# A change to a kernel

A Trainium2 kernel in raw Bass. Each change is traced through the code before it is run; then its result is given, and at the end why.

## The reference

~~~python
import numpy as np
import jax
import jax.numpy as jnp
def _softmax(x, axis=-1):
    return jax.nn.softmax(x, axis=axis)
def _gelu(x):
    return jax.nn.gelu(x, approximate=True)
def _silu(x):
    return jax.nn.silu(x)
def _sigmoid(x):
    return jax.nn.sigmoid(x)
def _layernorm(x, axis=-1, eps=1e-05):
    m = jnp.mean(x, axis=axis, keepdims=True)
    v = jnp.var(x, axis=axis, keepdims=True)
    return (x - m) / jnp.sqrt(v + eps)
def _scatter_add(tgt, idx, src, axis=0):
    return tgt.at[idx].add(src)
def _segment_sum(src, seg, n):
    return jax.ops.segment_sum(src, seg, n)
kernel_name = 'mk_recurrent_d1_jaxref_r8_34bced'
def setup_inputs(seed: int=0):
    np.random.seed(seed)
    _w = jnp.asarray
    def _L0_attn_setup():
        import jax, jax.numpy as jnp
        import numpy as np
        HIDDEN = 256
        KEY = 256
        EPS = 1e-05
        key = jax.random.key(seed)
        k1, k2, k3 = jax.random.split(key, 3)
        B, S = (4, 256)
        x = jax.random.normal(k1, (B, S, HIDDEN), dtype=jnp.float32)
        bq = 1.0 / np.sqrt(HIDDEN)
        qkv = jax.random.uniform(k2, (HIDDEN, KEY * 3), minval=-bq, maxval=bq, dtype=jnp.float32)
        bo = 1.0 / np.sqrt(KEY)
        o_proj = jax.random.uniform(k3, (KEY, HIDDEN), minval=-bo, maxval=bo, dtype=jnp.float32)
        gamma = jnp.ones((HIDDEN,), dtype=jnp.float32)
        beta = jnp.zeros((HIDDEN,), dtype=jnp.float32)
        return {'x': x, 'qkv': qkv, 'o_proj': o_proj, 'gamma': gamma, 'beta': beta}
    _L0_attn_in = _L0_attn_setup()
    def _L0_ffn_setup():
        import jax, jax.numpy as jnp
        import numpy as np
        B, S, H = (2, 64, 256)
        E, I, K = (64, 176, 6)
        NS = 2
        SH_I = I * NS
        key = jax.random.key(seed)
        ks = jax.random.split(key, 6)
        s = 0.02
        return {'hidden_states': jax.random.normal(ks[0], (B, S, H), jnp.float32), 'gate_w': jax.random.normal(ks[1], (E, H), jnp.float32) * s, 'experts_w1': jax.random.normal(ks[2], (E, I, H), jnp.float32) * s, 'experts_w2': jax.random.normal(ks[3], (E, H, I), jnp.float32) * s, 'shared_gate_up': jax.random.normal(ks[4], (2 * SH_I, H), jnp.float32) * s, 'shared_down': jax.random.normal(ks[5], (H, SH_I), jnp.float32) * s}
    _L0_ffn_in = _L0_ffn_setup()
    _d = {'L0_attn_x': _L0_attn_in['x'], 'L0_attn_qkv': _L0_attn_in['qkv'], 'L0_attn_o_proj': _L0_attn_in['o_proj'], 'L0_attn_gamma': _L0_attn_in['gamma'], 'L0_attn_beta': _L0_attn_in['beta'], 'L0_ffn_gate_w': _L0_ffn_in['gate_w'], 'L0_ffn_experts_w1': _L0_ffn_in['experts_w1'], 'L0_ffn_experts_w2': _L0_ffn_in['experts_w2'], 'L0_ffn_shared_gate_up': _L0_ffn_in['shared_gate_up'], 'L0_ffn_shared_down': _L0_ffn_in['shared_down']}
    _x0 = _d['L0_attn_x']
    _d['L0_attn_x'] = jax.random.normal(jax.random.fold_in(jax.random.key(seed), 1), (8, 256, 256), dtype=_x0.dtype)
    del _x0
    return _d
def reference(L0_attn_x, L0_attn_qkv, L0_attn_o_proj, L0_attn_gamma, L0_attn_beta, L0_ffn_gate_w, L0_ffn_experts_w1, L0_ffn_experts_w2, L0_ffn_shared_gate_up, L0_ffn_shared_down):
    def _L0_attn_ref(x, qkv, o_proj, gamma, beta):
        import jax, jax.numpy as jnp
        import numpy as np
        HIDDEN = 256
        KEY = 256
        EPS = 1e-05
        residual = x
        mu = jnp.mean(x, axis=-1, keepdims=True)
        var = jnp.mean((x - mu) ** 2, axis=-1, keepdims=True)
        x_norm = (x - mu) / jnp.sqrt(var + EPS) * gamma + beta
        q = x_norm @ qkv[:, :KEY]
        k = x_norm @ qkv[:, KEY:2 * KEY]
        v = x_norm @ qkv[:, 2 * KEY:]
        scale = 1.0 / jnp.sqrt(jnp.float32(KEY))
        scores = jnp.einsum('bsk,btk->bst', q, k) * scale
        S_len = x.shape[1]
        causal = jnp.tril(jnp.ones((S_len, S_len), dtype=bool))
        scores = jnp.where(causal[None], scores, -jnp.inf)
        attn = jax.nn.softmax(scores, axis=-1)
        out = attn @ v
        out = out @ o_proj
        return out + residual
    def _L0_ffn_ref(hidden_states, gate_w, experts_w1, experts_w2, shared_gate_up, shared_down):
        import jax, jax.numpy as jnp
        import numpy as np
        B, S, H = (2, 64, 256)
        E, I, K = (64, 176, 6)
        NS = 2
        SH_I = I * NS
        orig_shape = hidden_states.shape
        x = hidden_states.reshape(-1, orig_shape[-1])
        router_logits = x @ gate_w.T
        probs = jax.nn.softmax(router_logits, axis=-1)
        topk_w, topk_idx = jax.lax.top_k(probs, K)
        topk_w = topk_w / jnp.sum(topk_w, axis=-1, keepdims=True)
        combine = jnp.sum(jax.nn.one_hot(topk_idx, E, dtype=x.dtype) * topk_w[..., None], axis=1)
        h = jax.nn.silu(jnp.einsum('th,eih->tei', x, experts_w1))
        y = jnp.einsum('tei,ehi->teh', h, experts_w2)
        routed_out = jnp.einsum('teh,te->th', y, combine)
        gu = x @ shared_gate_up.T
        g, u = jnp.split(gu, 2, axis=-1)
        shared_out = jax.nn.silu(g) * u @ shared_down.T
        return (routed_out + shared_out).reshape(orig_shape)
    x = L0_attn_x
    xn = _layernorm(x, axis=-1)
    s = _L0_attn_ref(xn, L0_attn_qkv, L0_attn_o_proj, L0_attn_gamma, L0_attn_beta)
    g = _silu(_L0_ffn_ref(xn, L0_ffn_gate_w, L0_ffn_experts_w1, L0_ffn_experts_w2, L0_ffn_shared_gate_up, L0_ffn_shared_down))
    x = x + s * g
    return x
_drawn_inputs = setup_inputs
def setup_inputs(seed=0):
    import zlib
    import numpy as np
    out = dict(_drawn_inputs(seed))
    spreads = {'L0_attn_gamma': (1.0, 0.6), 'L0_attn_beta': (0.0, 0.8)}
    factors = {'L0_attn_qkv': 8.0,
     'L0_attn_o_proj': 8.0,
     'L0_ffn_gate_w': 6.305,
     'L0_ffn_experts_w1': 5.911,
     'L0_ffn_experts_w2': 5.885,
     'L0_ffn_shared_gate_up': 5.643,
     'L0_ffn_shared_down': 5.642}
    for name, (base, spread) in spreads.items():
        noise = np.random.default_rng([zlib.crc32(name.encode()), seed]).standard_normal(out[name].shape)
        drawn = base * np.exp(spread * noise) if base else spread * noise
        out[name] = jnp.asarray(drawn.astype(out[name].dtype))
    for name, factor in factors.items():
        out[name] = (out[name] * factor).astype(out[name].dtype)
    return out
~~~

## The kernel

This version passes the check below. Parts that the changes do not touch are left out, as marked.

~~~python
from contextlib import ExitStack
import concourse.bass as bass
from concourse import mybir
F32 = mybir.dt.float32
F16 = mybir.dt.float16
BF16 = mybir.dt.bfloat16
I32 = mybir.dt.int32
U32 = mybir.dt.uint32
ALU = mybir.AluOpType
ACT = mybir.ActivationFunctionType
AX_X = mybir.AxisListType.X
P = 128
def gated_moe_attention(nc, x, qkv_t, o_proj, gamma_beta, gate_t, w1_t, w2_main, w2_rest,
                        shared_up_t, shared_down_t, out):
    T, H = x.shape
    E, _, HC, I = w1_t.shape
    NT = T // P
    NB = 8
    S = T // NB
# ... lines 20 to 23 left out
    SI = shared_down_t.shape[0]
    SC = (SI + P - 1) // P
    SW = [min(P, SI - m * P) for m in range(SC)]
    GROUPS, GT = 4, NT // 4
# ... lines 28 to 37 left out
    with ExitStack() as ctx:
        def sb(name, shape, dt=F32):
            return ctx.enter_context(nc.sbuf_tensor(name, [P] + shape, dt))
# ... lines 41 to 44 left out
        bank = [ctx.enter_context(nc.psum_tensor(f"bank{i}", [P, 512], F32)) for i in range(8)]
        ident = sb("ident", [P])
        before = sb("before", [P], BF16)
# ... lines 48 to 59 left out
        select_a = sb("select_a", [RA, RA], F16)
        gb = sb("gb", [2, HC])
# ... lines 62 to 72 stand in the diff
        stats = sb("stats", [GT, 6])
        stats2 = sb("stats2", [NT, 6])
# ... lines 75 to 113 left out
        mean_var2 = sb("mean_var2", [NT, 2])
        rstd2 = sb("rstd2", [NT])
# ... lines 116 to 121 stand in the diff
        idx_sb = [[sb(f"idx_sb{c}{i}", [2], U32) for i in range(2)] for c in range(2)]
        used = {0: 0, 1: 0}
        def room(which, n):
            space = (space_a, space_b)[which]
            start = used[which]
            used[which] = start + n
            assert used[which] <= NT * RA * E // 2
            return space[:, start:start + n]
        y_sb = [room(0, 4 * H).rearrange("p (i s d) -> p i s d", i=2, s=2) for _ in range(2)]
        xg = [[room(0, 2 * H).rearrange("p (s d) -> p s d", s=2) for _ in range(2)] for _ in range(2)]
        hid = [room(0, 3 * P) for _ in range(2)]
        th = [room(0, 3 * P) for _ in range(2)]
        xg_t = [room(0, HC * SLOTS).rearrange("p (c s) -> p c s", c=HC) for _ in range(2)]
        used[0] = 0
        yg = [room(0, 2 * K * H).rearrange("p (s k d) -> p s k d", s=2, k=K) for _ in range(2)]
        z_sb = room(0, 2 * H).rearrange("p (s d) -> p s d", s=2)
        z_t = room(0, HC * S).rearrange("p (c s) -> p c s", c=HC)
        g_t = room(0, HC * S).rearrange("p (c s) -> p c s", c=HC)
        vo = room(1, 2 * H).rearrange("p (s d) -> p s d", s=2)
# ... lines 141 to 149 stand in the diff
        gated = room(1, 2 * H)
        out_sb = [room(1, 2 * H) for _ in range(2)]
# ... lines 152 to 157 left out
        x_in = [sem(f"x_in{g}") for g in range(GROUPS)]
        qkv_in, o_in, gb_in, gate_in, up_in = sem("qkv_in"), sem("o_in"), sem("gb_in"), sem("gate_in"), sem("up_in")
        pool_const, dve_const = sem("pool_const"), sem("dve_const")
        const_ready = sem("const_ready")
        wqk_done, wqk_ready = sem("wqk_done"), sem("wqk_ready")
        ln_step, var_ready, rstd_step, rstd_ready = sem("ln_step"), sem("var_ready"), sem("rstd_step"), sem("rstd_ready")
        xn_ready, xn_stored = sem("xn_ready"), sem("xn_stored")
        xnt_done, xnt_ready = sem("xnt_done"), sem("xnt_ready")
# ... lines 166 to 170 left out
        own_step, spread_ready, spread_done, slots_ready = (sem(n) for n in ("own_step", "spread_ready", "spread_done", "slots_ready"))
# ... lines 172 to 178 left out
        round_stored, extra_clear = sem("round_stored"), sem("extra_clear")
        gathers_begun, stores_begun, hot_a_begun = sem("gathers_begun"), sem("stores_begun"), sem("hot_a_begun")
# ... lines 181 to 187 left out
        gu_done, tg_ready, hg_step, hs_ready = sem("gu_done"), sem("tg_ready"), sem("hg_step"), sem("hs_ready")
        down_done, down_read, routed_step, ffn_th_ready = sem("down_done"), sem("down_read"), sem("routed_step"), sem("ffn_th_ready")
# ... lines 190 to 194 left out
        def rounds(eng, experts, again):
            experts(0)
            eng.wait_ge(most_ready, 1)
            n = eng.value_load(most_int[0:1, 0:1], min_val=1, max_val=T)
            with eng.If(n > SLOTS):
                with eng.Fori(1, ROUNDS) as r:
                    with eng.If(n > r * SLOTS):
# ... lines 202 to 215 stand in the diff
                sp.dma_start(w1_sb[c][:], w1_t[bass.ds(2 * p, 2), :, :, :].rearrange("o p c i -> p o c i")).then_inc(w1_in[c], 16)
            def load_w2(p, c, np):
                for i in range(2):
                    sp.wait_ge(y_done[i], np)
                sp.dma_start(w2_sb[c][:], w2_main[bass.ds(2 * p, 2), :, :].rearrange("o p d -> p o d")).then_inc(w2_in[c], 16)
                rest = w2_rest[bass.ds(2 * p, 2), :, :].rearrange("o p d -> p o d")
                sp.dma_start(w2r_sb[c][0:IR, :, 0, :], rest).then_inc(w2_in[c], 16)
                sp.dma_start(w2r_sb[c][64:64 + IR, :, 1, :], rest).then_inc(w2_in[c], 16)
            def store_y(p, c, np):
                for i in range(2):
                    sp.wait_ge(y_ready[i], np)
                rows = y_rows[bass.ds(2 * p * SLOTS, 2 * SLOTS), :].rearrange("(o t p) d -> p o t d", o=2, p=P)
                sp.dma_start(rows, y_sb[c][:]).then_inc(y_stored[c], 16)
            def first_weights(r):
                sp.wait_ge(w2r_clear, 2)
# ... lines 231 to 233 left out
            def experts(r):
# ... lines 235 to 242 left out
                sp.wait_ge(xn_stored, 16 * GROUPS)
                for c in range(2):
                    sp.wait_ge(y_stored[c], 16 * (E // 4) * (r + 1))
                sp.sem_inc(round_stored, 1)
            def again(r):
                first_weights(r)
                sp.wait_ge(extra_done, NT * r)
                sp.sem_inc(stores_begun, 1)
                experts(r)
            for g in range(GROUPS):
# ... lines 253 to 262 stand in the diff
                for i in range(2):
                    sp.wait_ge(out_ready[i], j + 1)
                    sp.dma_start(out_tiles[:, bass.ds(2 * (2 * j + i), 2), :],
                                 out_sb[i].rearrange("p (s d) -> p s d", s=2)).then_inc(out_stored[i], 16)
            for i in range(2):
                sp.wait_ge(out_stored[i], 16 * (NB // 2))
            sp.wait_ge(xn_stored, 16 * GROUPS)
        @block.gpsimd
        def _(pool):
# ... lines 272 to 292 left out
            def rstd_of(g):
                ts = slice(g * GT, (g + 1) * GT)
                pool.wait_ge(var_ready, g + 1)
                pool.tensor_scalar(var_eps[:, ts], mean_var[:, ts, 1], EPS, None, ALU.add).then_inc(rstd_step, 1)
                pool.wait_ge(rstd_step, g + 1)
                pool.tensor_tensor(rstd[:, ts], var_eps[:, ts], minus_half[:, ts], ALU.pow).then_inc(rstd_ready, 1)
            def count_before(g):
                pool.wait_ge(chosen_ready, g + 1)
                for t in range(g * GT, (g + 1) * GT):
                    if t:
                        pool.wait_ge(before_step, t)
                    pool.tensor_tensor(chosen_before[:, t + 1, :], chosen_before[:, t, :], chosen[:, t, :],
                                       ALU.add).then_inc(before_step, 1)
            rstd_of(0)
            rstd_of(1)
# ... lines 308 to 316 stand in the diff
                pool.wait_ge(idx_ready[c][i], n + 1)
                pool.wait_ge(xg_t_done[c][i], n)
                pool.sem_inc(gathers_begun, 1)
                for h in range(2):
                    pool.indirect_dma_start(xg[c][i][:, h, :], None, xn_rows,
                                            bass.IndirectOffsetOnAxis(ap=idx_sb[c][i][:, h:h + 1], axis=0)).then_inc(xg_in[c][i], 16)
            def experts(r):
                pool.wait_ge(xn_stored, 16 * GROUPS)
                pool.wait_ge(slots_ready, r + 1)
                pool.sem_inc(gathers_begun, 1)
# ... lines 327 to 330 left out
            def gather_extra(r):
                with pool.Fori(0, NT) as t:
                    n = r * NT + t
                    pool.wait_ge(extra_in, K * 16 * n)
                    pool.tensor_copy(yi_sb[0][:, 0:1, :], y_row[:, bass.ds(t, 1), :]).then_inc(extra_idx_ready, 1)
# ... lines 336 to 338 left out
                    pool.sem_inc(gathers_begun, 1)
                    for k in range(K):
                        pool.indirect_dma_start(yg[0][:, 0, k, :], None, y_rows,
                                                bass.IndirectOffsetOnAxis(ap=yi_sb[0][:, 0, k:k + 1], axis=0)).then_inc(extra_in, 16)
# ... lines 343 to 347 left out
            pool.tensor_scalar(var_eps[:], mean_var2[:, :, 1], EPS, None, ALU.add).then_inc(rstd2_step, 1)
            pool.tensor_scalar(minus_mean2[:], mean_var2[:, :, 0], -1.0, None, ALU.mult).then_inc(rstd2_step, 1)
# ... lines 350 to 352 left out
            pool.tensor_tensor(shift2[:], minus_mean2[:], rstd2[:], ALU.mult).then_inc(shift2_ready, 1)
            pool.wait_ge(fin_done, 1)
            pool.wait_ge(rounds_done, 1)
            with pool.Fori(0, NB // 2) as j:
                for i in range(2):
                    pool.wait_ge(yg_in[i], 2 * K * 16 * j)
                    pool.tensor_copy(yi_sb[i][:], y_row[:, bass.ds(2 * (2 * j + i), 2), :]).then_inc(yi_ready[i], 1)
                    pool.wait_ge(yi_ready[i], j + 1)
                    pool.wait_ge(combined[i], j)
                    pool.sem_inc(gathers_begun, 1)
                    for s in range(2):
                        for k in range(K):
                            pool.indirect_dma_start(yg[i][:, s, k, :], None, y_rows,
                                                    bass.IndirectOffsetOnAxis(ap=yi_sb[i][:, s, k:k + 1], axis=0)).then_inc(yg_in[i], 16)
# ... lines 367 to 372 left out
        def _(act):
            act.dma_start(gate_sb[:], gate_t).then_inc(gate_in, 16)
# ... lines 375 to 380 stand in the diff
                               hot_b[:, bass.ds(t, 1), :, :, :].rearrange("p o g b e -> p (o g b e)"), ACT.Copy,
                               scale=token_no[:, bass.ds(t, 1)]).then_inc(hot_b_scaled, 1)
            for g in range(GROUPS):
                for u in range(2):
                    act.wait_ge(xnt_done, 2 * g + u + 1)
                    t = g * GT + 2 * u
# ... lines 387 to 399 stand in the diff
                act.copy(xg_t[i][:].rearrange("p c s -> p (c s)"), bank[i][:]).then_inc(xg_t_ready[i], 1)
                act.wait_ge(up_done[i], n + 1)
                act.wait_ge(hid_ready[i], n)
                act.activation(th[i][:], bank[2 + i][:, 0:3 * P], ACT.Tanh, scale=0.5).then_inc(th_ready[i], 1)
            def experts(r):
                with act.Fori(0, E // 4) as j:
# ... lines 406 to 420 left out
            def z_evac(b):
                act.wait_ge(zt_done, b + 1)
                act.wait_ge(scores_done, b)
                for c in range(HC):
                    ins = act.activation(z_t[:, c, :], bank[3][:, c * S:(c + 1) * S], ACT.Identity,
                                         bias=gb[:, 1, c:c + 1], scale=gb[:, 0, c:c + 1])
                ins.then_inc(zt_ready, 1)
            def g_evac(b):
                act.wait_ge(gt_done, b + 1)
                act.copy(g_t.rearrange("p c s -> p (c s)"), bank[1][:]).then_inc(gt_ready, 1)
            def vo_evac(b):
# ... lines 432 to 443 stand in the diff
            def batch(b, i, n):
                first, last = (isinstance(b, int) and b == v for v in (0, NB - 1))
                if not last:
# ... lines 447 to 450 left out
                act.activation(probs[:, 0:P], scores[:, 0:P], ACT.Exp, bias=row_bias[:, 0:1], scale=SCALE,
# ... lines 452 to 462 stand in the diff
                    g_evac(b + 1)
                if not first:
                    ffn_tanh(b - 1, 1 - i, n)
                if not last:
# ... lines 467 to 470 left out
            z_evac(0)
# ... lines 472 to 476 left out
        def _(dve):
# ... lines 478 to 495 left out
            def normalise(g):
                dve.wait_ge(rstd_ready, g + 1)
                for t in range(g * GT, (g + 1) * GT):
                    ins = dve.tensor_scalar(xn_all[:, t, :], x_all[:, t, :], mean_var[:, t, 0:1], rstd[:, t:t + 1],
                                            ALU.subtract, ALU.mult)
                ins.then_inc(xn_ready, 1)
# ... lines 502 to 507 stand in the diff
                ins.then_inc(route_step, 1)
                dve.wait_ge(route_step, rs[0])
            def route(g):
# ... lines 511 to 517 left out
                dve.tensor_scalar(neg_max[:, ts], top8[:, ts, 0], -1.0, None, ALU.mult).then_inc(top_ready, 1)
# ... lines 519 to 523 left out
            def rank(g):
# ... lines 525 to 527 left out
                dve.scalar_tensor_tensor(out=rank_int[:, ts], in0=flat(chosen), scalar=-float(BIG),
                                         in1=bank[4 + g // 2][:, (g % 2) * GT * E:(g % 2 + 1) * GT * E],
                                         op0=ALU.mult, op1=ALU.add).then_inc(rank_step, 1)
# ... lines 531 to 555 left out
            dve.tensor_reduce(same_expert[:], ident[:].rearrange("p (a e) -> p e a", a=RA), AX_X, ALU.add).then_inc(dve_const, 1)
            dve.tensor_reduce(partition_a[:], ident[:].rearrange("p (a e) -> p a e", a=RA), AX_X, ALU.add).then_inc(dve_const, 1)
# ... lines 558 to 572 left out
            rank(1)
            route(2)
# ... lines 575 to 583 stand in the diff
                dve.scalar_tensor_tensor(out=hid[i][:], in0=th[i][:], scalar=1.0, in1=bank[2 + i][:, 0:3 * P],
                                         op0=ALU.add, op1=ALU.mult).then_inc(hid_ready[i], 1)
# ... lines 586 to 589 left out
            def finish(r, t):
                n = 6 * (NT * r + t)
                row = lambda a: a[:, bass.ds(t, 1), :].rearrange("p o e -> p (o e)")
                ranks = rank_int[:, bass.ds(t * E, E)]
                dve.wait_ge(exp_ready, GROUPS)
# ... lines 595 to 601 left out
                dve.scalar_tensor_tensor(out=f_k1[:], in0=row(chosen), scalar=ABOVE, in1=f_slot[:],
                                         op0=ALU.mult, op1=ALU.subtract).then_inc(fin_step, 1)
# ... lines 604 to 616 left out
                dve.tensor_scalar(row(weight)[:, 0:K], f_wk[:, 0:K], f_inv[:, 0:1], 0.5, ALU.mult, ALU.mult).then_inc(fin_step, 1)
            def place_slots(r):
                n = 4 * r
                for h in range(2):
                    dve.wait_ge(hot_a_read, 2 * r + h + 1)
                    dve.tensor_tensor(own[:, h * 512:(h + 1) * 512].rearrange("p (g e) -> p g e", e=EG),
                                      bank[6 + h][:].rearrange("p (g e) -> p g e", e=EG),
                                      same_expert[:].unsqueeze(1).broadcast_to([P, 64, EG]), ALU.mult).then_inc(own_step, 1)
                dve.wait_ge(own_step, n + 2)
                with nc.allow_low_precision(reason="one number below 2048 among zeros"):
                    dve.tensor_reduce(lists[:], own[:].rearrange("p (g e) -> p g e", e=EG), AX_X, ALU.add).then_inc(own_step, 1)
                dve.wait_ge(own_step, n + 3)
                dve.tensor_tensor(spread, lists[:].rearrange("p (g b) -> p g b", g=E // EG).unsqueeze(2).broadcast_to([P, E // EG, RA, RA]),
                                  select_a[:].unsqueeze(1).broadcast_to([P, E // EG, RA, RA]), ALU.mult).then_inc(spread_ready, 1)
                dve.wait_ge(spread_done, r + 1)
                dve.tensor_copy(slot_token[:], bank[6][:, 0:2 * E].rearrange("p (h e) -> p h e", h=2)).then_inc(slots_ready, 1)
# ... lines 633 to 638 stand in the diff
                        y_evac(u, 0, n0 + 2 * t + u, m0 + t)
                        if not (isinstance(t, int) and t == NT - 1 and u == 1):
# ... lines 641 to 643 left out
                def statistics2(t):
                    for u in range(2):
                        ins = dve.bn_stats(stats2[:, bass.ds(2 * t + u, 1), :].rearrange("p o d -> p (o d)"),
                                           xn_all[:, bass.ds(2 * t + u, 1), :].rearrange("p o d -> p (o d)"))
                    ins.then_inc(stats2_step, 1)
                if isinstance(r, int):
# ... lines 650 to 656 left out
                    with dve.Fori(NT // 2, NT - 1) as t:
                        four(t)
                else:
                    with dve.Fori(0, NT - 1) as t:
# ... lines 661 to 666 stand in the diff
                    dve.wait_ge(extra_in, K * 16 * (n + 1))
                    dve.wait_ge(extra_step, K * n)
                    dve.tensor_copy(wk_sb[:, 0:1, 0:K], weight[:, bass.ds(t, 1), 0:K]).then_inc(extra_step, 1)
                    for k in range(K):
                        dve.wait_ge(extra_step, K * n + k + 1)
                        dve.scalar_tensor_tensor(out=total, in0=yg[0][:, 0, k, :], scalar=wk_sb[:, 0, k:k + 1], in1=total,
                                                 op0=ALU.mult, op1=ALU.add).then_inc(extra_step if k < K - 1 else extra_done, 1)
            def again(r):
                add_extra(r - 1)
                dve.tensor_scalar(round_rank_a[:].rearrange("p t e -> p (t e)"), rank_a[:].rearrange("p t e -> p (t e)"),
                                  round_a[:, bass.ds(r, 1)], None, ALU.subtract).then_inc(own_step, 1)
                dve.wait_ge(own_step, 4 * r)
                dve.sem_inc(hot_a_begun, 1)
                with dve.Fori(0, NT) as t:
# ... lines 681 to 684 left out
            dve.wait_ge(extra_clear, 1)
            dve.wait_ge(count_done, 1)
# ... lines 687 to 692 stand in the diff
                dve.wait_ge(scores_done, b + 1)
                dve.wait_ge(probs_ready, b)
                dve.tensor_tensor(scores, bank[3][:, 0:3 * P], causal[:], ALU.add).then_inc(scores_read, 1)
                dve.wait_ge(scores_read, b + 1)
                dve.tensor_reduce(row_max[:, 0:1], scores[:, 0:P], AX_X, ALU.max)
# ... lines 698 to 720 stand in the diff
                for q in rows:
# ... lines 722 to 731 stand in the diff
                for s in range(2):
                    ins = dve.scalar_tensor_tensor(out=att[:, s * H:(s + 1) * H], in0=bank[6][:, s * H:(s + 1) * H],
                                                   scalar=row_inv[:, s:s + 1],
                                                   in1=xn_all[:, bass.ds(2 * b + s, 1), :].rearrange("p o d -> p (o d)"),
                                                   op0=ALU.mult, op1=ALU.add)
# ... lines 737 to 741 left out
            def final(b, i, n):
                dve.wait_ge(ffn_th_ready, b + 1)
                dve.scalar_tensor_tensor(out=gated, in0=ffn_th, scalar=1.0, in1=ffn.rearrange("p s d -> p (s d)"),
                                         op0=ALU.add, op1=ALU.mult).then_inc(final_step, 1)
                dve.wait_ge(pv_read, b + 1)
                dve.wait_ge(final_step, 2 * b + 1)
                dve.tensor_tensor(gated, gated, att, ALU.mult).then_inc(final_step, 1)
                dve.wait_ge(final_step, 2 * b + 2)
                dve.wait_ge(out_stored[i], 16 * n)
                dve.scalar_tensor_tensor(out=out_sb[i], in0=gated, scalar=0.5,
                                         in1=x_all[:, bass.ds(2 * b, 2), :].rearrange("p s d -> p (s d)"),
                                         op0=ALU.mult, op1=ALU.add).then_inc(out_ready[i], 1)
# ... lines 754 to 777 stand in the diff
            attended(NB - 1)
            final(NB - 1, 1, NB // 2 - 1)
        @block.tensor
        def _(pe):
            def product(t, first=False, last=False):
                for g in range(E // EG):
                    ins = pe.matmul(bank[6 + g // 4][:, (g % 4) * P:(g % 4 + 1) * P],
                                    hot_a[:, bass.ds(t, 1), g, :, :].rearrange("p o a e -> p (o a e)"),
                                    hot_b[:, bass.ds(t, 1), g, :, :].rearrange("p o b e -> p (o b e)"),
                                    start=first and g % 4 == 0, stop=last, skip_group_check=True)
                    if last and g % 4 == 3:
                        ins.then_inc(hot_a_read, 1)
            def rank(g):
                dst = bank[4 + g // 2][:, (g % 2) * GT * E:(g % 2 + 1) * GT * E]
# ... lines 792 to 803 left out
            def logits_of(g):
                pe.wait_ge(xn_ready, g + 1)
                for u in range(2):
                    if g:
                        pe.wait_ge(xnt_ready, 2 * (g - 1) + u + 1)
# ... lines 809 to 815 left out
                for i in range(GT):
                    t = g * GT + i
                    pe.wait_ge(xnt_ready, 2 * g + i // 2 + 1)
                    for c in range(HC):
# ... lines 820 to 836 stand in the diff
                for h in range(2):
                    for g in range(E // EG):
# ... lines 839 to 871 left out
            def experts(r):
                n0, m0 = r * (E // 2), r * (E // 4)
                def steps(j, c, last=False):
# ... lines 875 to 877 left out
                    if not last:
                        transpose_x(d, 0, n + 1, m_next)
                    down(c, 0, n, m)
                    if not last:
                        up(d, 0, n + 1, m_next)
                        transpose_x(d, 1, n + 1, m_next)
                    down(c, 1, n, m)
# ... lines 885 to 890 stand in the diff
                steps(E // 4 - 1, 0)
                steps(E // 4 - 1, 1, last=True)
# ... lines 893 to 896 left out
            def again(r):
# ... lines 898 to 900 left out
                with pe.Fori(1, NT - 1) as t:
# ... lines 902 to 906 left out
                product(NT - 1, last=True)
                place_slots(r)
                experts(r)
# ... lines 910 to 930 stand in the diff
                pe.wait_ge(z_ready, b + 1)
                pe.wait_ge(scores_read, b)
                for s in range(2):
                    for c in range(HC):
                        ins = pe.transpose(bank[3][:, c * S + s * P:c * S + (s + 1) * P], z_sb[:, s, c * P:(c + 1) * P], ident[:])
                ins.then_inc(zt_done, 1)
# ... lines 937 to 944 left out
            def vo_of(b):
                pe.wait_ge(vo_ready, b)
                for s in range(2):
                    for k in range(HC):
                        ins = pe.matmul(bank[2][:, s * H:(s + 1) * H], z_t[:, k, s * P:(s + 1) * P], wvo[:, k, :],
                                        start=k == 0, stop=k == HC - 1)
                ins.then_inc(vo_done, 1)
            def scores_of(b):
                pe.wait_ge(gt_ready, b + 1)
                for s in range(2):
                    cols = (slice(0, P), slice(P, 3 * P))[s]
                    for k in range(HC):
# ... lines 957 to 979 stand in the diff
                    ins = pe.transpose(bank[0][:, m * P:(m + 1) * P], probs[:, m * P:(m + 1) * P], ident[:])
                ins.then_inc(pt_done, 1)
                if not last:
# ... lines 983 to 985 left out
                pe.wait_ge(pv_read, b)
# ... lines 987 to 1003 stand in the diff
            scores_of(0)
            batches(batch, pe)
def kernel(L0_attn_x, L0_attn_qkv, L0_attn_o_proj, L0_attn_gamma, L0_attn_beta, L0_ffn_gate_w,
# ... lines 1007 to 1011 left out
    B, S, H = x.shape
    HC = H // P
# ... lines 1014 to 1016 left out
    E, I, _ = w1.shape
# ... lines 1018 to 1038 left out
~~~

## The check

Each version is built for the chip and then run in the instruction-level simulator with its race detector on. The run must end, and the outputs must be finite and agree with the reference within bounds. A version can fail by a data race, a semaphore race, a deadlock, NaN or inf, wrong values, a read of memory that it has not written, or a refusal by the build. The simulator fills memory that was never written with NaN and refuses most reads of bytes that still belong to an earlier tile.

## Change 1, to the kernel above

~~~diff
--- before.py
+++ after.py
@@ -62,11 +62,11 @@
         gate_sb = sb("gate_sb", [HC, E])
         wqk = sb("wqk", [HC, H])
         wvo = sb("wvo", [HC, H])
-        shared_sb = sb("shared_sb", [2 * HC * SI + SC * H])
-        up_sb = shared_sb[:, 0:2 * HC * SI].rearrange("p (c i) -> p c i", c=HC)
-        down_sb = shared_sb[:, 2 * HC * SI:].rearrange("p (m d) -> p m d", m=SC)
-        qkv_sb = shared_sb[:, 0:3 * HC * H].rearrange("p (w c d) -> p w c d", w=3, c=HC)
-        o_sb = shared_sb[:, 3 * HC * H:4 * HC * H].rearrange("p (c d) -> p c d", c=HC)
+        up_sb = sb("up_sb", [HC, 2 * SI])
+        down_sb = sb("down_sb", [SC, H])
+        tg = [sb(f"tg{c}", [S]) for c in range(2)]
+        hg = [sb(f"hg{c}", [S]) for c in range(2)]
+        hs = sb("hs", [SC, S])
         x_all = sb("x_all", [NT, H])
         xn_all = sb("xn_all", [NT, H])
         xn_t = sb("xn_t", [HC, T])
@@ -116,6 +116,8 @@
         minus_mean2 = sb("minus_mean2", [NT])
         shift2 = sb("shift2", [NT])
         extra = sb("extra", [NT, H])
+        qkv_sb = extra[:, 2:2 + 3 * HC, :].rearrange("p (w c) d -> p w c d", w=3)
+        o_sb = extra[:, 2 + 3 * HC:2 + 4 * HC, :]
         w1_sb = [sb(f"w1_sb{c}", [2, HC, I]) for c in range(2)]
         w2_sb = [sb(f"w2_sb{c}", [2, H]) for c in range(2)]
         w2r_sb = [sb(f"w2r_sb{c}", [2, 2, H]) for c in range(2)]
@@ -141,9 +143,6 @@
         scores = room(1, 3 * P)
         probs = room(1, 3 * P)
         probs_t = room(1, 3 * P)
-        tg = [room(1, S) for _ in range(2)]
-        hg = [room(1, S) for _ in range(2)]
-        hs = room(1, SC * S).rearrange("p (m s) -> p m s", m=SC)
         ffn = room(1, 2 * H).rearrange("p (s d) -> p s d", s=2)
         ffn_th = room(1, 2 * H)
         att = room(1, 2 * H)
@@ -202,14 +201,21 @@
                         again(r)
         def batches(body, eng):
             body(0, 0, 0)
-            with eng.Fori(0, NB // 2 - 1) as j:
+            body(1, 1, 0)
+            with eng.Fori(1, NB // 2 - 1) as j:
+                body(2 * j, 0, j - 1)
                 body(2 * j + 1, 1, j)
-                body(2 * j + 2, 0, j)
+            body(NB - 2, 0, NB // 2 - 2)
             body(NB - 1, 1, NB // 2 - 1)
+        def in_extra(b):
+            return isinstance(b, int) and b in (0, NB - 1)
         @block.sync
         def _(sp):
             for g in range(GROUPS):
                 sp.dma_start(x_all[:, g * GT:(g + 1) * GT, :], x_tiles[:, g * GT:(g + 1) * GT, :]).then_inc(x_in[g], 16)
+            sp.dma_start(up_sb[:], shared_up_t).then_inc(up_in, 16)
+            for m in range(SC):
+                sp.dma_start(down_sb[0:SW[m], m, :], shared_down_t[m * P:m * P + SW[m], :]).then_inc(up_in, 16)
             def load_w1(p, c, np):
                 for i in range(2):
                     sp.wait_ge(up_done[i], np)
@@ -253,10 +259,6 @@
                 sp.wait_ge(xn_ready, g + 1)
                 sp.dma_start(xn_tiles[:, g * GT:(g + 1) * GT, :], xn_all[:, g * GT:(g + 1) * GT, :]).then_inc(xn_stored, 16)
             first_weights(0)
-            sp.wait_ge(wqk_done, 2)
-            sp.dma_start(up_sb, shared_up_t).then_inc(up_in, 16)
-            for m in range(SC):
-                sp.dma_start(down_sb[0:SW[m], m, :], shared_down_t[m * P:m * P + SW[m], :]).then_inc(up_in, 16)
             rounds(sp, experts, again)
             sp.sem_inc(rounds_done, 1)
             with sp.Fori(0, NB // 2) as j:
@@ -308,9 +310,11 @@
             rstd_of(2)
             count_before(0)
             rstd_of(3)
-            for g in range(1, GROUPS):
-                count_before(g)
-            pool.memset(extra[:], 0.0).then_inc(extra_clear, 1)
+            count_before(1)
+            count_before(2)
+            count_before(3)
+            pool.wait_ge(wqk_done, 2)
+            pool.memset(extra[:, 2:NT - 2, :], 0.0).then_inc(extra_clear, 1)
             def gather_x(e, c, i, n):
                 pool.wait_ge(xg_in[c][i], 32 * n)
                 pool.tensor_copy(idx_sb[c][i][:], slot_token[:, :, bass.ds(e, 1)].rearrange("p h o -> p (h o)")).then_inc(idx_ready[c][i], 1)
@@ -375,6 +379,12 @@
             act.dma_start(qkv_sb, qkv_t).then_inc(qkv_in, 16)
             act.dma_start(o_sb, o_proj.rearrange("(c p) n -> p c n", p=P)).then_inc(o_in, 16)
             act.dma_start(gb[:], gamma_beta).then_inc(gb_in, 16)
+            def gate_tanh(v, c, m, src):
+                q = SC * v + m
+                act.wait_ge(gu_done, q + 1)
+                if not isinstance(q, int) or q >= 2:
+                    act.wait_ge(hs_ready, q - 1)
+                act.activation(tg[c][0:SW[m], :], src[0:SW[m], 0:S], ACT.Tanh, scale=0.5).then_inc(tg_ready, 1)
             def scale_b(t, n):
                 act.wait_ge(hot_b_ready, n + 1)
                 act.activation(hot_b[:, bass.ds(t, 1), :, :, :].rearrange("p o g b e -> p (o g b e)"),
@@ -387,13 +397,19 @@
                     act.copy(xn_t[:, :, t * P:(t + 2) * P], bank[u][:].rearrange("p (c s) -> p c s", c=HC)).then_inc(xnt_ready, 1)
                 if g:
                     exps(act, g - 1)
+            for w, dst in enumerate((wqk, wvo)):
+                act.wait_ge(wqk_done, w + 1)
+                act.copy(dst[:].rearrange("p c n -> p (c n)"), bank[w][:]).then_inc(wqk_ready, 1)
             for g in range(GROUPS):
                 for t in range(g * GT, (g + 1) * GT):
                     scale_b(t, t)
+                if g < SC:
+                    gate_tanh(0, g % 2, g, bank[g % 2])
             exps(act, GROUPS - 1)
-            for w, dst in enumerate((wqk, wvo)):
-                act.wait_ge(wqk_done, w + 1)
-                act.copy(dst[:].rearrange("p c n -> p (c n)"), bank[w][:]).then_inc(wqk_ready, 1)
+            act.wait_ge(down_done, 1)
+            act.activation(extra[:, 0:2, :].rearrange("p s d -> p (s d)"), bank[1][:], ACT.Copy, scale=0.5).then_inc(down_read, 1)
+            for m in range(SC):
+                gate_tanh(1, (SC + m) % 2, m, bank[7 - m % 2])
             def expert(c, i, n, m):
                 act.wait_ge(xg_t_done[c][i], m + 1)
                 act.wait_ge(up_done[i], n)
@@ -432,12 +448,6 @@
                 act.wait_ge(vo_done, b + 1)
                 act.wait_ge(pv_done, b)
                 act.copy(vo.rearrange("p s d -> p (s d)"), bank[2][:]).then_inc(vo_ready, 1)
-            def gate_tanh(b, i, m):
-                c = (SC * i + m) % 2
-                act.wait_ge(gu_done, SC * b + m + 1)
-                if not (isinstance(b, int) and b == 0 and m < 2):
-                    act.wait_ge(hs_ready, SC * b + m - 1)
-                act.activation(tg[c][0:SW[m], :], bank[4 + c][0:SW[m], 0:S], ACT.Tanh, scale=0.5).then_inc(tg_ready, 1)
             def ffn_tanh(b, i, n):
                 act.wait_ge(combined[i], n + 1)
                 act.activation(ffn_th, ffn.rearrange("p s d -> p (s d)"), ACT.Tanh, scale=0.5).then_inc(ffn_th_ready, 1)
@@ -452,11 +462,13 @@
                                accum_out=row_sum[:, 0:1])
                 act.activation(probs[:, P:3 * P], scores[:, P:3 * P], ACT.Exp, bias=row_bias[:, 1:2], scale=SCALE,
                                accum_out=row_sum[:, 1:2]).then_inc(probs_ready, 1)
-                gate_tanh(b, i, 0)
-                gate_tanh(b, i, 1)
-                if not last:
-                    z_evac(b + 1)
-                gate_tanh(b, i, 2)
+                shared = not in_extra(b)
+                for m in range(SC):
+                    c = (SC * (1 - i) + m) % 2
+                    if m == SC - 1 and not last:
+                        z_evac(b + 1)
+                    if shared:
+                        gate_tanh(b + 1, c, m, bank[4 + c])
                 act.wait_ge(pt_done, b + 1)
                 act.copy(probs_t, bank[0][:, 0:3 * P]).then_inc(pt_ready, 1)
                 if not last:
@@ -502,6 +514,16 @@
             def by_group(ranks, t):
                 return (ranks[:, bass.ds(t, 1), :].rearrange("p o (g e) -> p (o g) e", e=EG).unsqueeze(2)
                         .broadcast_to([P, E // EG, RA, EG]))
+            def shared_hidden(v, c, m, src):
+                q, w = SC * v + m, SW[m]
+                dve.wait_ge(tg_ready, q + 1)
+                if not isinstance(q, int) or q >= 2:
+                    dve.wait_ge(hs_ready, q - 1)
+                dve.scalar_tensor_tensor(out=hg[c][0:w, :], in0=tg[c][0:w, :], scalar=1.0, in1=src[0:w, 0:S],
+                                         op0=ALU.add, op1=ALU.mult).then_inc(hg_step, 1)
+                dve.wait_ge(hg_step, q + 1)
+                dve.wait_ge(down_done, v)
+                dve.tensor_tensor(hs[0:w, m, :], hg[c][0:w, :], src[0:w, S:2 * S], ALU.mult).then_inc(hs_ready, 1)
             rs = [0]
             def step(ins):
                 rs[0] += 1
@@ -575,9 +597,12 @@
             one_hots(1)
             rank(2)
             route(3)
+            shared_hidden(0, 0, 0, bank[0])
             one_hots(2)
             rank(3)
+            shared_hidden(0, 1, 1, bank[1])
             one_hots(3)
+            shared_hidden(0, 0, 2, bank[0])
             def hidden(i, n):
                 dve.wait_ge(th_ready[i], n + 1)
                 dve.wait_ge(y_done[i], n)
@@ -633,6 +658,9 @@
             def experts(r):
                 n0, m0 = r * (E // 2), r * (E // 4)
                 hidden(0, n0)
+                if isinstance(r, int):
+                    dve.wait_ge(down_done, 2)
+                    dve.tensor_scalar(extra[:, NT - 2:NT, :].rearrange("p s d -> p (s d)"), bank[6][:], 0.5, None, ALU.mult).then_inc(down_read, 1)
                 def four(t):
                     for u in range(2):
                         hidden(1, n0 + 2 * t + u)
@@ -661,6 +689,8 @@
                         four(t)
                 four(NT - 1)
             def add_extra(r):
+                dve.wait_ge(down_read, 2)
+                dve.sem_inc(hot_a_begun, 1)
                 with dve.Fori(0, NT) as t:
                     total = extra[:, bass.ds(t, 1), :].rearrange("p o d -> p (o d)")
                     n = r * NT + t
@@ -687,6 +717,8 @@
             dve.tensor_reduce(most[:], bank[2][:, 0:E], AX_X, ALU.max).then_inc(count_read, 1)
             dve.wait_ge(count_read, 1)
             dve.tensor_copy(most_int[:], most[:]).then_inc(most_ready, 1)
+            for m in range(SC):
+                shared_hidden(1, (SC + m) % 2, m, bank[7 - m % 2])
             rounds(dve, experts, again)
             dve.memset(wk_sb[:], 0.0).then_inc(fin_done, 1)
             def softmax_head(b):
@@ -698,23 +730,14 @@
                 dve.tensor_reduce(row_max[:, 1:2], scores[:, P:3 * P], AX_X, ALU.max).then_inc(max_ready, 1)
                 dve.wait_ge(max_ready, b + 1)
                 dve.tensor_scalar(row_bias[:], row_max[:], -SCALE, None, ALU.mult).then_inc(bias_ready, 1)
-            def shared_hidden(b, i, m):
-                c, w = (SC * i + m) % 2, SW[m]
-                dve.wait_ge(tg_ready, SC * b + m + 1)
-                if not isinstance(b, int) or SC * b + m >= 2:
-                    dve.wait_ge(hs_ready, SC * b + m - 1)
-                dve.scalar_tensor_tensor(out=hg[c][0:w, :], in0=tg[c][0:w, :], scalar=1.0, in1=bank[4 + c][0:w, 0:S],
-                                         op0=ALU.add, op1=ALU.mult).then_inc(hg_step, 1)
-                dve.wait_ge(hg_step, SC * b + m + 1)
-                dve.wait_ge(down_done, b)
-                dve.tensor_tensor(hs[0:w, m, :], hg[c][0:w, :], bank[4 + c][0:w, S:2 * S], ALU.mult).then_inc(hs_ready, 1)
             def add_shared(b):
-                dve.wait_ge(down_done, b + 1)
                 dve.wait_ge(ffn_th_ready, b)
                 dve.wait_ge(final_step, 2 * b)
-                dve.scalar_tensor_tensor(out=ffn.rearrange("p s d -> p (s d)"), in0=bank[7][:], scalar=0.5,
-                                         in1=extra[:, bass.ds(2 * b, 2), :].rearrange("p s d -> p (s d)"),
-                                         op0=ALU.mult, op1=ALU.add).then_inc(down_read, 1)
+                if not in_extra(b):
+                    dve.wait_ge(down_done, b + 2)
+                    dve.scalar_tensor_tensor(out=ffn.rearrange("p s d -> p (s d)"), in0=bank[7][:], scalar=0.5,
+                                             in1=extra[:, bass.ds(2 * b, 2), :].rearrange("p s d -> p (s d)"),
+                                             op0=ALU.mult, op1=ALU.add).then_inc(down_read, 1)
                 dve.tensor_copy(wk_sb[:, :, 0:K], weight[:, bass.ds(2 * b, 2), 0:K]).then_inc(routed_step, 1)
             def combine(b, i, n, rows):
                 before = 2 * K * b
@@ -722,10 +745,12 @@
                     k, s = q // 2, q % 2
                     if q == 0:
                         dve.wait_ge(yg_in[i], 2 * K * 16 * (n + 1))
-                        dve.wait_ge(down_read, b + 1)
+                        if not in_extra(b):
+                            dve.wait_ge(down_read, b + 2)
                     dve.wait_ge(routed_step, before + max(q, 1))
                     dve.scalar_tensor_tensor(out=ffn[:, s, :], in0=yg[i][:, s, k, :], scalar=wk_sb[:, s, k:k + 1],
-                                             in1=ffn[:, s, :], op0=ALU.mult, op1=ALU.add
+                                             in1=extra[:, 2 * b + s, :] if in_extra(b) and q < 2 else ffn[:, s, :],
+                                             op0=ALU.mult, op1=ALU.add
                                              ).then_inc(combined[i] if q == 2 * K - 1 else routed_step, 1)
             def attended(b):
                 dve.wait_ge(pv_done, b + 1)
@@ -754,24 +779,29 @@
             def batch(b, i, n):
                 first = isinstance(b, int) and b == 0
                 pb, pi = b - 1, 1 - i
+                def hidden_here(m):
+                    if not in_extra(b):
+                        c = (SC * (1 - i) + m) % 2
+                        shared_hidden(b + 1, c, m, bank[4 + c])
                 softmax_head(b)
                 if not first:
                     add_shared(pb)
                     combine(pb, pi, n, range(0, 2))
-                shared_hidden(b, i, 0)
+                hidden_here(0)
                 if not first:
                     attended(pb)
                     combine(pb, pi, n, range(2, 4))
-                shared_hidden(b, i, 1)
+                hidden_here(1)
                 if not first:
                     combine(pb, pi, n, range(4, 8))
-                shared_hidden(b, i, 2)
+                hidden_here(2)
                 if not first:
                     combine(pb, pi, n, range(8, 2 * K))
                 inverse(b)
                 dve.wait_ge(inv_ready, b + 1)
                 if not first:
                     final(pb, pi, n)
+            dve.wait_ge(down_read, 2)
             batches(batch, dve)
             add_shared(NB - 1)
             combine(NB - 1, 1, NB // 2 - 1, range(2 * K))
@@ -820,17 +850,54 @@
                         ins = pe.matmul(bank[2 + g % 2][:, i * E:(i + 1) * E], xn_t[:, c, t * P:(t + 1) * P],
                                         gate_sb[:, c, :], start=c == 0, stop=c == HC - 1)
                 ins.then_inc(logits_done, 1)
+            def weights_product(w):
+                left_w = qkv_sb[:, (0, 2)[w], :, :]
+                right_w = (qkv_sb[:, 1, :, :], o_sb)[w]
+                for m in range(HC):
+                    for k in range(HC):
+                        ins = pe.matmul(bank[w][:, m * H:(m + 1) * H], left_w[:, k, m * P:(m + 1) * P],
+                                        right_w[:, k, :], start=k == 0, stop=k == HC - 1)
+                ins.then_inc(wqk_done, 1)
+            def gate_up(v, c, m, dst):
+                q = SC * v + m
+                b = (0, NB - 1)[v] if isinstance(v, int) and v < 2 else v - 1
+                if not isinstance(q, int) or q >= 2:
+                    pe.wait_ge(hs_ready, q - 1)
+                for part in range(2):
+                    for k in range(HC):
+                        ins = pe.matmul(dst[0:SW[m], part * S:(part + 1) * S],
+                                        up_sb[:, k, part * SI + m * P:part * SI + m * P + SW[m]],
+                                        xn_t[:, k, bass.ds(b * S, S)], start=k == 0, stop=k == HC - 1)
+                ins.then_inc(gu_done, 1)
+            def shared_down(v, dst):
+                pe.wait_ge(hs_ready, SC * (v + 1))
+                pe.wait_ge(down_read, v)
+                for s in range(2):
+                    for m in range(SC):
+                        ins = pe.matmul(dst[:, s * H:(s + 1) * H], hs[0:SW[m], m, s * P:(s + 1) * P],
+                                        down_sb[0:SW[m], m, :], start=m == 0, stop=m == SC - 1)
+                ins.then_inc(down_done, 1)
             logits_of(0)
             logits_of(1)
             rank(0)
             logits_of(2)
             rank(1)
             logits_of(3)
+            pe.wait_ge(qkv_in, 16)
+            pe.wait_ge(o_in, 16)
+            pe.wait_ge(xnt_ready, 2 * GROUPS)
+            weights_product(0)
+            weights_product(1)
             products(0)
             rank(2)
+            pe.wait_ge(up_in, 16 * (1 + SC))
+            pe.wait_ge(wqk_ready, 2)
+            gate_up(0, 0, 0, bank[0])
             products(1)
             rank(3)
+            gate_up(0, 1, 1, bank[1])
             products(2)
+            gate_up(0, 0, 2, bank[0])
             products(3)
             def place_slots(r):
                 pe.wait_ge(spread_ready, r + 1)
@@ -885,6 +952,8 @@
                 transpose_x(0, 0, n0, m0)
                 up(0, 0, n0, m0)
                 transpose_x(0, 1, n0, m0)
+                if isinstance(r, int):
+                    shared_down(1, bank[6])
                 with pe.Fori(0, E // 4 - 1) as j:
                     steps(j, 0)
                     steps(j, 1)
@@ -910,21 +979,13 @@
             pe.wait_ge(before_step, NT)
             pe.wait_ge(logits_ready, GROUPS)
             pe.matmul(bank[2][:, 0:E], ones[:], chosen_before[:, NT, :], start=True, stop=True).then_inc(count_done, 1)
-            pe.wait_ge(qkv_in, 16)
-            pe.wait_ge(o_in, 16)
-            pe.wait_ge(xnt_ready, 2 * GROUPS)
-            def weights_product(w):
-                left_w = qkv_sb[:, (0, 2)[w], :, :]
-                right_w = (qkv_sb[:, 1, :, :], o_sb)[w]
-                for m in range(HC):
-                    for k in range(HC):
-                        ins = pe.matmul(bank[w][:, m * H:(m + 1) * H], left_w[:, k, m * P:(m + 1) * P],
-                                        right_w[:, k, :], start=k == 0, stop=k == HC - 1)
-                ins.then_inc(wqk_done, 1)
-            weights_product(0)
+            shared_down(0, bank[1])
             place_slots(0)
-            weights_product(1)
-            pe.wait_ge(wqk_ready, 2)
+            gate_up(1, 1, 0, bank[7])
+            pe.wait_ge(slots_ready, 1)
+            gate_up(1, 0, 1, bank[6])
+            gate_up(1, 1, 2, bank[7])
+            pe.wait_ge(down_read, 1)
             pe.wait_ge(count_read, 1)
             rounds(pe, experts, again)
             def transpose_z(b):
@@ -957,23 +1018,15 @@
                         ins = pe.matmul(bank[3][:, cols], g_t[:, k, s * P:(s + 1) * P], z_t[:, k, 0:(s + 1) * P],
                                         start=k == 0, stop=k == HC - 1)
                 ins.then_inc(scores_done, 1)
-            def gate_up(b, i, m):
-                c = (SC * i + m) % 2
-                if not (isinstance(b, int) and b == 0 and m < 2):
-                    pe.wait_ge(hs_ready, SC * b + m - 1)
-                for part in range(2):
-                    for k in range(HC):
-                        ins = pe.matmul(bank[4 + c][0:SW[m], part * S:(part + 1) * S],
-                                        up_sb[:, k, part * SI + m * P:part * SI + m * P + SW[m]],
-                                        xn_t[:, k, bass.ds(b * S, S)], start=k == 0, stop=k == HC - 1)
-                ins.then_inc(gu_done, 1)
             def batch(b, i, n):
                 last = isinstance(b, int) and b == NB - 1
-                gate_up(b, i, 0)
-                gate_up(b, i, 1)
-                if not last:
-                    transpose_z(b + 1)
-                gate_up(b, i, 2)
+                shared = not in_extra(b)
+                for m in range(SC):
+                    c = (SC * (1 - i) + m) % 2
+                    if m == SC - 1 and not last:
+                        transpose_z(b + 1)
+                    if shared:
+                        gate_up(b + 1, c, m, bank[4 + c])
                 pe.wait_ge(probs_ready, b + 1)
                 pe.wait_ge(pt_ready, b)
                 for m in range(3):
@@ -987,17 +1040,11 @@
                 pe.matmul(bank[6][:, 0:H], probs_t[:, 0:P], vo[:, 0, :], start=True, stop=True)
                 pe.matmul(bank[6][:, H:2 * H], probs_t[:, P:2 * P], vo[:, 0, :], start=True, stop=False)
                 pe.matmul(bank[6][:, H:2 * H], probs_t[:, 2 * P:3 * P], vo[:, 1, :], start=False, stop=True).then_inc(pv_done, 1)
-                pe.wait_ge(hs_ready, SC * (b + 1))
-                pe.wait_ge(down_read, b)
-                for s in range(2):
-                    for m in range(SC):
-                        ins = pe.matmul(bank[7][:, s * H:(s + 1) * H], hs[0:SW[m], m, s * P:(s + 1) * P],
-                                        down_sb[0:SW[m], m, :], start=m == 0, stop=m == SC - 1)
-                ins.then_inc(down_done, 1)
+                if shared:
+                    shared_down(b + 1, bank[7])
                 if not last:
                     vo_of(b + 1)
                     scores_of(b + 1)
-            pe.wait_ge(up_in, 16 * (1 + SC))
             transpose_z(0)
             g_of(0)
             vo_of(0)
~~~

### Trace

1. The hunks in order.
   - `shared_sb` is split into `up_sb` and `down_sb`. `tg`, `hg`, `hs` become own tensors.
   - `qkv_sb` and `o_sb` become views of `extra`.
   - The rooms for `tg`, `hg`, `hs` leave space 1.
   - `batches` is re-peeled, and `in_extra` is new.
   - The up and down loads move to the head of sync.
   - Pool's memset covers `extra[:, 2:NT-2]` after `wqk_done` 2.
   - ACT gets `gate_tanh(v, c, m, src)`, early wqk copies, and an evacuation of bank 1 into `extra[:, 0:2]`.
   - DVE gets `shared_hidden(v, ...)`, an evacuation of bank 6 into `extra[:, 14:16]`, an added `hot_a_begun` increment, and altered `add_shared` and `combine`.
   - PE gets early weight products, `gate_up` for visits 0 and 1 on banks 0, 1, 7, 6, and `shared_down` on banks 1, 6, 7.

2. Shapes. T=2048, NT=16, S=256, HC=2, SI=352, SC=3, SW=128,128,96. `up_sb` plus `down_sb` is 1408+768=2176 floats, equal to the old `shared_sb`. The new `tg`, `hg`, `hs` add 512+512+768=1792 floats, 7168 bytes per partition. The total cannot be formed, since allocations are left out. `extra` has 16 rows: qkv takes rows 2..7 and o_proj rows 8..9. Both lie inside the memset rows 2..13.

3. Does the memset overwrite weights still needed? Pool waits `wqk_done` 2, which PE posts on the last matmul of the second product. The Trainium skill's tensor engine page states that matmuls complete in program order, so all reads of both views are over. DMA into the views is ordered through `qkv_in` and `o_in` before PE reads. Rows 0,1 and 14,15 are not cleared; each is wholly written by one evacuation of 512 columns. Closed.

4. The `batches` loop. Calls are (0,0,0), (1,1,0), then j=1: (2,0,0),(3,1,1), j=2: (4,0,1),(5,1,2), then (6,0,2),(7,1,3). The old form gave the same triples for every b. Register b only takes 2..5, so `in_extra` false is right there.

5. Visit numbers. Visit 0 is b=0, visit 1 is b=7, visit v=b+1 covers b=1..6. Buffer parity should follow q=3v+m. Visit 0 uses c=0,1,0; visit 1 uses 1,0,1; b=1 uses 0,1,0; b=2 uses 1,0,1. They alternate, so waiting `hs_ready` q-1 releases the q-2 user each time. In `gate_up`, `v - 1` restores b from v.

6. Banks for visit 0. Weight products write banks 0 and 1 after `xnt_ready` 8, so all transposes there are evacuated. `gate_up(0,0,0,bank[0])` waits `wqk_ready` 2. m=1 writes bank 1. m=2 waits `hs_ready` 1, by which DVE has read bank 0 twice, after ACT's tanh. `shared_down(0, bank[1])` waits `hs_ready` 3, past bank 1's reads. Is bank 1 free before expert transposes? PE waits `down_read` 1 before `rounds`. Yes.

7. Banks for visit 1. `gate_up(1,1,0,bank[7])` follows `place_slots(0)`, whose `spread_ready` wait comes after DVE has read banks 6 and 7 into `own`. Bank 6 is taken only after `slots_ready` 1, when DVE has copied `slot_token`. m=2 in bank 7 waits `hs_ready` 4, the q=3 result. ACT and DVE name `bank[7 - m % 2]`: 7, 6, 7, as PE does.

8. Can the early order deadlock? PE runs logits 0..3, weight products, products(0), rank(2), gate_up m0, products(1), rank(3), m1, products(2), m2, products(3). ACT runs exps to group 2, the wqk copies, then scale group 0, tanh 0, group 1, tanh 1, group 2, tanh 2, group 3. DVE runs one_hots(1), rank(2), route(3), hidden 0, one_hots(2), rank(3), hidden 1, one_hots(3), hidden 2. DVE's rank(2) needs PE past products(0), which needs ACT's group 0 and wqk copies, which need route(2), already behind on DVE. Hidden 0 needs gate_up m0 and ACT past group 0 only. Rank(3) needs products(1), thus ACT past tanh 0 and group 1, whose one-hots exist. Hidden 2 needs products(2), whose one-hots were issued earlier. No cycle. Pool reaches its new wait after `count_before(3)`, and PE's `wqk_done` does not depend on the memset.

9. The second evacuation. PE issues `shared_down(1, bank[6])` after `transpose_x(0, 1)`, waiting `hs_ready` 6 and `down_read` 1. DVE has finished visit 1 before `rounds`, so 6 arrives. DVE runs `hidden(0, n0)` first, needing only the first `up`, which precedes the product. No cycle. What keeps an expert's y product out of bank 6 during DVE's read? `down(c, 0)` may start on `hid_ready[0]`, posted before that read; `down(c, 1)` needs a later DVE instruction. The y banks are in left-out lines, so no fault follows from the print; the i=0 product clashes only if it uses bank 6.

10. `down_read` is incremented by ACT, then by DVE. Could a wait for 1 be met by DVE? DVE's increment needs `down_done` 2, which needs PE past its wait for 1. The order is forced. For value 2 both are required, and DVE waits 2 before `batches`, covering ACT's write of rows 0,1.

11. Batch counts. b=1 uses visit 2: `shared_down` waits `hs_ready` 9 and `down_read` 2; `add_shared` waits `down_done` 3 and `combine` waits `down_read` 3. b=6 is visit 7, with 8 and 8. For b=0 and 7, `combine` takes `extra[:, 2 * b + s]` for q=0,1, once for each s, then `ffn`. `routed_step` still gains 2K per batch. `ffn` reuse is guarded by the kept waits on `ffn_th_ready` b and `final_step` 2b. The scale 0.5 is applied in both evacuations, and overflow rounds add on top only after `down_read` 2.

12. `hot_a_begun` now rises twice in `again`. No printed line waits on it; the other `_begun` semaphores are likewise only incremented in print.

13. Loads. `up_in` still counts 64 and is waited before gate_up. `hs[0:96, 2]` matches `down_sb[0:96, 2]`, so no unwritten partition is read. All new PSUM operands belong to PE, ACT or DVE; each DVE instruction has one PSUM input and writes SBUF.

14. Weighing. The riskiest new access is DVE's read of bank 6 inside `experts`, beside the y products. It is closed for i=1 by `hid_ready[1]` and left to unseen bank names for i=0. The 7 KiB of growth is a smaller risk. Every printed semaphore count agrees, so the forecast is that the version passes.

Verdict before the run: it passes the check (chance of passing: 80 in 100).

### Result

The version passed the check.

## Why change 1 passed

A near version gave wrong values:

~~~text
output 0 (8, 256, 256): relative error 6.991e-02 (under 2e-2 is asked for); farthest at (0, 218, 185): -117.46553039550781 for -417.4787902832031
~~~

From that version to this one:

~~~diff
--- before.py
+++ after.py
@@ -202,8 +202,12 @@
         def batches(body, eng):
             body(0, 0, 0)
-            with eng.Fori(0, NB // 2 - 1) as j:
+            body(1, 1, 0)
+            with eng.Fori(1, NB // 2 - 1) as j:
+                body(2 * j, 0, j - 1)
                 body(2 * j + 1, 1, j)
-                body(2 * j + 2, 0, j)
+            body(NB - 2, 0, NB // 2 - 2)
             body(NB - 1, 1, NB // 2 - 1)
+        def in_extra(b):
+            return isinstance(b, int) and b in (0, NB - 1)
         @block.sync
         def _(sp):
@@ -459,5 +463,5 @@
                 act.activation(probs[:, P:3 * P], scores[:, P:3 * P], ACT.Exp, bias=row_bias[:, 1:2], scale=SCALE,
                                accum_out=row_sum[:, 1:2]).then_inc(probs_ready, 1)
-                shared = not (first or last)
+                shared = not in_extra(b)
                 for m in range(SC):
                     c = (SC * (1 - i) + m) % 2
@@ -727,6 +731,4 @@
                 dve.wait_ge(max_ready, b + 1)
                 dve.tensor_scalar(row_bias[:], row_max[:], -SCALE, None, ALU.mult).then_inc(bias_ready, 1)
-            def in_extra(b):
-                return isinstance(b, int) and b in (0, NB - 1)
             def add_shared(b):
                 dve.wait_ge(ffn_th_ready, b)
@@ -859,5 +861,5 @@
             def gate_up(v, c, m, dst):
                 q = SC * v + m
-                b = {0: 0, 1: NB - 1}[v] if isinstance(v, int) else v - 1
+                b = (0, NB - 1)[v] if isinstance(v, int) and v < 2 else v - 1
                 if not isinstance(q, int) or q >= 2:
                     pe.wait_ge(hs_ready, q - 1)
@@ -1019,5 +1021,5 @@
             def batch(b, i, n):
                 last = isinstance(b, int) and b == NB - 1
-                shared = not isinstance(b, int)
+                shared = not in_extra(b)
                 for m in range(SC):
                     c = (SC * (1 - i) + m) % 2
~~~

The risk is that `in_extra` is a Python test, while DVE works one batch behind: `batch` calls `add_shared(pb)` and `combine(pb, ...)` with `pb = b - 1`. The rule, from the code, is `isinstance(b, int) and b in (0, NB - 1)`: a loop-register expression whose value is 0 returns False.

In the near version batch 1 ran as `body(2 * j + 1, 1, j)` at j=0, so `pb` was a register expression worth 0. `add_shared` then took the ordinary branch. Its wait `down_done` 2 was already met by visits 0 and 1. It added half of `bank[7]` to `extra[:, 0:2]`, which already held batch 0's finished shared output. Bank 7 most likely still held `gate_up(1, 1, 2, bank[7])`: `shared_down(2, bank[7])` needs `hs_ready` 9, which DVE posts later. The values were finite and wrong, and the message's farthest element is in batch 0.

Here `body(1, 1, 0)` makes `pb` the integer 0. The loop has b=2 to 5, so `pb` is 1 to 4; the last two batches give 5 and 6, and the closing calls pass the integer 7. Since b=1 and b=6 are now integers that need shared work, PE tests `shared = not in_extra(b)` and `gate_up` tests `v < 2`.

On a chip. No chip run of this version is shown, and a pass in the simulator leaves that open.

The trace in hindsight. The forecast was right. Step 4 comes nearest the cause: its triples and register range 2 to 5 are correct, but it tests only `b`, not `pb = b - 1`, on which DVE branches. Step 11 says that for b=0 and 7 `combine` takes `extra`, without showing that 0 arrives as an integer through the peeled `body(1, 1, 0)`. The riskiest place was therefore not closed. Step 9's doubt over bank 6 rested on left-out y bank names; the clean simulator run with its race detector leaves no race there in the tested run. Step 8 rested partly on left-out bodies of `products` and `exps`, and step 2 on a space total that could not be formed; the build settles the latter.

To carry over. When a change picks a branch with `isinstance(b, int)`, trace the type and value of every argument derived from b, such as `b - 1` in a body that runs one batch behind, at the first register trip. When a loop is peeled for this, check that the other engines' tests still treat the newly integer batches as ordinary ones.
